# Output projection of the graph layer in split float32r products, with the bias added on TensorE and the ELU taken from PSUM on ScalarE

A Trainium2 kernel in raw Bass, reviewed for correctness before it was run.

## The reference

~~~python
import numpy as np
import jax
import jax.numpy as jnp
def _softmax(x, axis=-1):
    return jax.nn.softmax(x, axis=axis)
def _gelu(x):
    return jax.nn.gelu(x, approximate=True)
def _silu(x):
    return jax.nn.silu(x)
def _sigmoid(x):
    return jax.nn.sigmoid(x)
def _layernorm(x, axis=-1, eps=1e-05):
    m = jnp.mean(x, axis=axis, keepdims=True)
    v = jnp.var(x, axis=axis, keepdims=True)
    return (x - m) / jnp.sqrt(v + eps)
def _scatter_add(tgt, idx, src, axis=0):
    return tgt.at[idx].add(src)
def _segment_sum(src, seg, n):
    return jax.ops.segment_sum(src, seg, n)
kernel_name = 'mk_adj_ffn_d1_adj_r2_e5c3f9'
def setup_inputs(seed: int=0):
    np.random.seed(seed)
    _w = jnp.asarray
    def _rec_inputs():
        import jax
        import jax.numpy as jnp
        _gk = jax.random.key(seed)
        x = -0.0002928 + 1 * jax.random.normal(jax.random.fold_in(_gk, 1), (2048, 512), jnp.float32)
        _w = (1.0 + jnp.arange(2048, dtype=jnp.float32)) ** (-0.5)
        _w = _w / _w.mean()
        _pij = jnp.clip(0.0078125 * _w[:, None] * _w[None, :], 0.0, 1.0)
        _a = jax.random.uniform(jax.random.fold_in(_gk, 2), (2048, 2048)) < _pij
        _af = _a.astype(jnp.float32)
        adj = _af
        return (x, adj)
    x, adj = _rec_inputs()
    def _L0_gnn_setup():
        import jax, jax.numpy as jnp
        import numpy as np
        N = 2048
        D_IN = 512
        H = 16
        DH = D_IN // H
        ALPHA = 0.2
        MASK_VAL = -65500.0
        key = jax.random.key(seed)
        ks = jax.random.split(key, 7)
        x = jax.random.normal(ks[0], (N, D_IN), dtype=jnp.float32)
        adj = jax.random.randint(ks[1], (N, N), 0, 2).astype(jnp.float32)
        s = 1.0 / np.sqrt(D_IN)
        W_seq = jax.random.normal(ks[2], (D_IN, D_IN), dtype=jnp.float32) * s
        a1 = jax.random.normal(ks[3], (DH,), dtype=jnp.float32) / np.sqrt(DH)
        a2 = jax.random.normal(ks[4], (DH,), dtype=jnp.float32) / np.sqrt(DH)
        W_out = jax.random.normal(ks[5], (D_IN, D_IN), dtype=jnp.float32) * s
        b_out = jax.random.normal(ks[6], (D_IN,), dtype=jnp.float32) * 0.01
        return {'x': x, 'adj': adj, 'W_seq': W_seq, 'a1': a1, 'a2': a2, 'W_out': W_out, 'b_out': b_out}
    _L0_gnn_all = _L0_gnn_setup()
    _L0_gnn_in = {k: v for k, v in _L0_gnn_all.items() if k in ('W_seq', 'a1', 'a2', 'W_out', 'b_out')}
    del _L0_gnn_all
    def _L0_ffn_setup():
        import jax, jax.numpy as jnp
        import numpy as np
        NUM_EXPERTS = 8
        CAPACITY_FACTOR = 1.0
        key = jax.random.key(seed)
        k1, k2, k3, k4 = jax.random.split(key, 4)
        B, S, D, E, F = (8, 1024, 512, NUM_EXPERTS, 2048)
        x = jax.random.normal(k1, (B, S, D), dtype=jnp.float32)
        router_w = jax.random.normal(k2, (D, E), dtype=jnp.float32) * D ** (-0.5)
        w1 = jax.random.normal(k3, (E, D, F), dtype=jnp.float32) * D ** (-0.5)
        w2 = jax.random.normal(k4, (E, F, D), dtype=jnp.float32) * F ** (-0.5)
        return {'x': x, 'router_w': router_w, 'w1': w1, 'w2': w2}
    _L0_ffn_all = _L0_ffn_setup()
    _L0_ffn_in = {k: v for k, v in _L0_ffn_all.items() if k in ('router_w', 'w1', 'w2')}
    del _L0_ffn_all
    return {'x': x, 'adj': adj, 'L0_gnn_W_seq': _L0_gnn_in['W_seq'], 'L0_gnn_a1': _L0_gnn_in['a1'], 'L0_gnn_a2': _L0_gnn_in['a2'], 'L0_gnn_W_out': _L0_gnn_in['W_out'], 'L0_gnn_b_out': _L0_gnn_in['b_out'], 'L0_ffn_router_w': _L0_ffn_in['router_w'], 'L0_ffn_w1': _L0_ffn_in['w1'], 'L0_ffn_w2': _L0_ffn_in['w2']}
def reference(x, adj, L0_gnn_W_seq, L0_gnn_a1, L0_gnn_a2, L0_gnn_W_out, L0_gnn_b_out, L0_ffn_router_w, L0_ffn_w1, L0_ffn_w2):
    import jax
    import jax.numpy as jnp
    def _L0_gnn_ref(x, adj, W_seq, a1, a2, W_out, b_out):
        import jax, jax.numpy as jnp
        import numpy as np
        N = 2048
        D_IN = 512
        H = 16
        DH = D_IN // H
        ALPHA = 0.2
        MASK_VAL = -65500.0
        seq = (x @ W_seq).reshape(N, H, DH)
        score1 = jnp.einsum('nhd,d->hn', seq, a1)
        score2 = jnp.einsum('nhd,d->hn', seq, a2)
        scores = score1[:, :, None] + score2[:, None, :]
        scores = jax.nn.leaky_relu(scores, negative_slope=ALPHA)
        scores = scores + (1.0 - adj)[None, :, :] * MASK_VAL
        attn = jax.nn.softmax(scores, axis=-1)
        hidden = jnp.einsum('hij,jhd->ihd', attn, seq).reshape(N, D_IN)
        hidden = hidden @ W_out + b_out
        return jax.nn.elu(hidden)
    def _L0_ffn_ref(x, router_w, w1, w2):
        import jax, jax.numpy as jnp
        import numpy as np
        NUM_EXPERTS = 8
        CAPACITY_FACTOR = 1.0
        B, S, D = x.shape
        E = router_w.shape[1]
        T = B * S
        C = int(CAPACITY_FACTOR * T / E)
        x_flat = x.reshape(T, D)
        logits = x_flat @ router_w
        probs = jax.nn.softmax(logits, axis=-1)
        expert_idx = jnp.argmax(probs, axis=-1)
        gate = jnp.take_along_axis(probs, expert_idx[:, None], axis=1)[:, 0]
        onehot = jax.nn.one_hot(expert_idx, E, dtype=jnp.float32)
        pos_all = jnp.cumsum(onehot, axis=0) - 1.0
        pos = jnp.take_along_axis(pos_all, expert_idx[:, None], axis=1)[:, 0]
        pos = pos.astype(jnp.int32)
        keep = (pos < C).astype(x_flat.dtype)
        pos_c = jnp.clip(pos, 0, C - 1)
        expert_in = jnp.zeros((E, C, D), dtype=x_flat.dtype)
        expert_in = expert_in.at[expert_idx, pos_c].add(x_flat * keep[:, None])
        hidden = jax.nn.gelu(jnp.einsum('ecd,edf->ecf', expert_in, w1))
        expert_out = jnp.einsum('ecf,efd->ecd', hidden, w2)
        y = expert_out[expert_idx, pos_c] * (gate * keep)[:, None]
        return y.reshape(B, S, D)
    x = x + _L0_gnn_ref(_layernorm(x, axis=-1), adj, L0_gnn_W_seq, L0_gnn_a1, L0_gnn_a2, L0_gnn_W_out, L0_gnn_b_out)
    x = x + _L0_ffn_ref(_layernorm(x, axis=-1)[None], L0_ffn_router_w, L0_ffn_w1, L0_ffn_w2)[0]
    return x
_drawn_inputs = setup_inputs
def setup_inputs(seed=0):
    import zlib
    import numpy as np
    out = dict(_drawn_inputs(seed))
    spreads = {}
    factors = {'L0_gnn_b_out': 4.136}
    for name, (base, spread) in spreads.items():
        noise = np.random.default_rng([zlib.crc32(name.encode()), seed]).standard_normal(out[name].shape)
        drawn = base * np.exp(spread * noise) if base else spread * noise
        out[name] = jnp.asarray(drawn.astype(out[name].dtype))
    for name, factor in factors.items():
        out[name] = (out[name] * factor).astype(out[name].dtype)
    return out
~~~

## The kernel before

This version passed the check below.

Parts that the change does not touch are left out, as marked.

~~~python
from contextlib import ExitStack
import concourse.bass as bass
from concourse import mybir
ALU = mybir.AluOpType
ACT = mybir.ActivationFunctionType
AX = mybir.AxisListType
F32 = mybir.dt.float32
BF16 = mybir.dt.bfloat16
F16 = mybir.dt.float16
I32 = mybir.dt.int32
U8 = mybir.dt.uint8
F8 = mybir.dt.float8e4
U32 = mybir.dt.uint32
F32R = mybir.dt.float32r
P = 128
EPS = 1e-5
ALPHA = 0.2
LO = 2048.0
SHIFT = 256.0
STEEP = 2.0 ** 100
EDGE = 112.0
OFF = 4096
DVE_TILES = (2, 5, 8, 11, 14)
# ... lines 24 to 52 left out
def gnn_moe(nc, x, adj, W_seq, a1, a2, W_out, b_out, router_w, w1, w2, out):
    N, D = x.shape
    DH = a1.shape[0]
    H = D // DH
    E, _, F = w1.shape
    C = N // E
    T = N // P
    DK = D // P
    FT = F // P
    CT = C // P
    GP = FT // 2
    WC = 4
    FC = FT // WC
    DC = DH + 1
    VC = 2 * DC
    ROW = D + 4
    ACT_TILES = [j for j in range(T) if j not in DVE_TILES]
    ROW_LOADS = 4
    XB = 4
    NT, NM = 11, 8
    assert len(ACT_TILES) % NT == 0 and T % NM == 0
    s1T_dram = nc.dram_tensor("s1T_dram", (H, N), F32, kind="Internal").ap()
    slots_dram = nc.dram_tensor("slots_dram", (E * C, ROW), F32, kind="Internal").ap()
    with ExitStack() as ctx:
        def sem(name):
            return ctx.enter_context(nc.semaphore(name))
        CONST = 14336
        SIZE = 212608
        arena = ctx.enter_context(nc.sbuf_tensor("arena", [P, SIZE // 4], F32))
# ... lines 82 to 94 left out
        ARENA = 16512
# ... lines 96 to 104 left out
        AA = after("AA", [P, H, T, 2], F32)
# ... lines 106 to 130 left out
        MAIN = cursor[0]
# ... lines 132 to 150 left out
        wseq_sb = at(start_of["a_row0"], "wseq_sb", [P, DK, D], F32)
        w_score = after("w_score", [P, DK, 2 * H], F32)
        assert cursor[0] <= start_of["mask0"]
        x_in = [at(start_of["mask0"] + k * D * 4, f"x_in{k}", [P, D], F32) for k in range(XB)]
        HC = D // 2
        wcat_hi = at(start_of["above0"], "wcat_hi", [P, DK, 2, HC + H], F32R)
        wcat_lo = after("wcat_lo", [P, DK, 2, HC + H], F32R)
        xnT_hi = [after(f"xnT_hi{k}", [P, DK, P], F32R) for k in range(2)]
        xnT_lo = [after(f"xnT_lo{k}", [P, DK, P], F32R) for k in range(2)]
        assert cursor[0] <= start_of["hid"]
        s1T = at(start_of["mask0"], "s1T", [H, N], F32)
        assert cursor[0] + 6 * H * T * 4 <= SIZE
        sumB = [after(f"sumB{k}", [P, H, T], F32) for k in range(6)]
        rows = at(MAIN, "rows", [P, T, ROW], F32)
        heads = [after(f"heads{k}", [P, D], F32) for k in range(2)]
        headsT = [after(f"headsT{k}", [P, DK, P], F32) for k in range(2)]
        z = [after(f"z{k}", [P, D], F32) for k in range(2)]
        xn2 = [after(f"xn2_{k}", [P, D], F32) for k in range(2)]
        xn2T = [after(f"xn2T{k}", [P, DK, P], F32) for k in range(2)]
        assert cursor[0] <= start_of["hid"], (cursor[0], start_of["hid"])
        def parts(offset, name, shape):
            raw = at(offset, f"{name}_raw", shape, F32)
            lo = at(offset, f"{name}_lo", shape, F32R)
            return raw, after(f"{name}_hi", shape, F32R), lo
        W_BASE = SIZE - 2 * WC * 2 * FC * D * 4
        w2_raw, w2_hi, w2_lo = zip(*(parts(W_BASE + c * 2 * FC * D * 4, f"w2_{c}", [P, FC, D]) for c in range(WC)))
        w1_raw, w1_hi, w1_lo = zip(*(parts(W_BASE + (WC + c) * 2 * FC * D * 4, f"w1_{c}", [P, DK, F // WC]) for c in range(WC)))
        xT_hi = [at(CONST, "xT_hi0", [P, DK, C], F32R), after("xT_hi1", [P, DK, C], F32R)]
        xT_lo = [after(f"xT_lo{k}", [P, DK, C], F32R) for k in range(2)]
        h_raw, h_hi, h_lo = parts(cursor[0], "h", [P, FT, C])
        slot_rows = [after("slot_rows0", [P, ROW], F32)]
        slot_rows += [after(f"slot_rows{k}", [P, ROW], F32) for k in range(1, 2 * CT)]
        slot_xn = [after(f"slot_xn{k}", [P, D], F32) for k in range(CT)]
        y = [after(f"y{k}", [P, D], F32) for k in range(CT)]
        assert cursor[0] <= W_BASE, (cursor[0], W_BASE)
        ez = [at(start_of["scores"], "ez0", [P, D], F32), at(start_of["uu"], "ez1", [P, D], F32)]
        rt = [at(start_of["heads0"] + 512 * k, f"rt{k}", [P, T, E], F32) for k in range(8)]
        rt1 = [at(start_of["heads0"] + 4096 + 64 * k, f"rt1_{k}", [P, T], F32) for k in range(6)]
        cum_b = at(start_of["heads0"] + 4608, "cum_b", [P, T, E], BF16)
        oh_b = at(start_of["heads0"] + 4864, "oh_b", [P, T, E], BF16)
        ps = ctx.enter_context(nc.psum_tensor("ps", [P, 8, 512], F32))
        node_ps = ps[:, :, :].rearrange("p b (i c) -> p (b i) c", i=2)
# ... lines 193 to 203 left out
        seq_product, seq_ready = sem("seq_product"), sem("seq_ready")
        s1_turned, s1T_ready, s1T_out = sem("s1_turned"), sem("s1T_ready"), sem("s1T_out")
        bmax_ready, bmax_turned = sem("bmax_ready"), sem("bmax_turned")
        bdiag_ready, bmax_spread = sem("bdiag_ready"), sem("bmax_spread")
        var_ready, dev_ready = sem("var_ready"), sem("dev_ready")
        args_ready, exps_ready, factors_ready = sem("args_ready"), sem("exps_ready"), sem("factors_ready")
        a_row_in = [sem(f"a_row_in{k}") for k in range(2)]
        relu_ready, above_ready = sem("relu_ready"), sem("above_ready")
        mask_ready, mask_used = sem("mask_ready"), sem("mask_used")
        value_ready, table_ready = sem("value_ready"), sem("table_ready")
        head_summed, lo_ready, sums_free = sem("head_summed"), sem("lo_ready"), sem("sums_free")
        head_done = sem("head_done")
        post_in, rows_in = sem("post_in"), sem("rows_in")
        heads_ready, heads_turned, headsT_ready = sem("heads_ready"), sem("heads_turned"), sem("headsT_ready")
        proj_product, z_ready, ez_ready = sem("proj_product"), sem("z_ready"), sem("ez_ready")
        mean_ready, row_ready = sem("mean_ready"), sem("row_ready")
        xn2_ready, xn2_turned, xn2T_ready = sem("xn2_ready"), sem("xn2_turned"), sem("xn2T_ready")
        logit_product, logits_ready, x1_out = sem("logit_product"), sem("logits_ready"), sem("x1_out")
        top_gap, top_exp, onehot_ready = sem("top_gap"), sem("top_exp"), sem("onehot_ready")
        counts_ready, slots_ready, scattered = sem("counts_ready"), sem("slots_ready"), sem("scattered")
        token_number = sem("token_number")
        waited = sem("waited")
        w1_in, w2_in = ([sem(f"w{m}_in{c}") for c in range(WC)] for m in (1, 2))
        w_hi_ready, w_ready, w2_used = sem("w_hi_ready"), sem("w_ready"), sem("w2_used")
        xT_hi_ready, h_hi_ready = sem("xT_hi_ready"), sem("h_hi_ready")
        slot_in = [sem(f"slot_in{k}") for k in range(2)]
        sx_ready, sx_turned, xT_ready = sem("sx_ready"), sem("sx_turned"), sem("xT_ready")
        h_product, h_ready, y_product, y_ready = sem("h_product"), sem("h_ready"), sem("y_product"), sem("y_ready")
        y_out = [sem(f"y_out{c}") for c in range(CT)]
        def wait_apart(eng, sem, count):
            wait(eng, sem, count)
            if not isinstance(count, int):
                eng.sem_inc(waited, 1)
# ... lines 237 to 245 left out
        def _(sp):
# ... lines 247 to 250 left out
            def load(t, m):
                k = m % 2
                wait(sp, xn_ready, t - XB + 1)
                sp.dma_start(x_in[m][:], x[bass.ds(t * P, P), :]).then_inc(x_loaded[m], 16)
                wait(sp, deg_ready, t - 1)
                sp.dma_start(adj_in[k][:], adj[bass.ds(t * P, P), :]).then_inc(adj_loaded[k], 16)
            in_pairs(sp, T, XB, T, load, by=XB)
            sp.wait_ge(consts, 8)
# ... lines 259 to 265 left out
            def load_a(h, k):
                wait(sp, mask_ready, (h - 1) * T)
                sp.dma_start(a_row[k][:], s1T_dram[bass.ds(h, 1), :].broadcast_to([P, N])).then_inc(a_row_in[k], 16)
            in_pairs(sp, H, 2, H, load_a)
            sp.dma_start(wout_sb[:], W_out.rearrange("(k p) n -> p k n", p=P)).then_inc(post_in, 16)
            sp.dma_start(bout_bc[:], b_out.rearrange("(o d) -> o d", o=1).broadcast_to([P, D])).then_inc(post_in, 16)
            sp.wait_ge(head_summed, 2 * H)
            sp.wait_ge(head_done, H)
            for q in range(ROW_LOADS):
                n = T // ROW_LOADS
                sp.dma_start(rows[:, q * n:(q + 1) * n, 0:D],
                             x[q * n * P:(q + 1) * n * P, :].rearrange("(t p) d -> p t d", p=P)).then_inc(rows_in, 16)
            def load_w1(e, c):
                sp.dma_start(w1_raw[c][:], w1[bass.ds(e, 1), :, c * (F // WC):(c + 1) * (F // WC)]
                             .rearrange("o (k p) f -> p (o k) f", p=P)).then_inc(w1_in[c], 16)
            def load_w2(e, c):
                sp.dma_start(w2_raw[c][:], w2[bass.ds(e, 1), c * FC * P:(c + 1) * FC * P, :]
                             .rearrange("o (k p) d -> p (o k) d", p=P)).then_inc(w2_in[c], 16)
            for c in range(WC):
                load_w1(0, c)
            load_w2(0, WC - 1)
            def store(t, k):
                sp.wait_ge(row_ready, t + 1)
                sp.dma_start(out[bass.ds(t * P, P), :], rows[:, bass.ds(t, 1), 0:D].rearrange("p o d -> p (o d)")).then_inc(x1_out, 16)
            in_pairs(sp, T, 2, T, store)
            sp.wait_ge(heads_ready, T)
            for c in range(WC - 1):
                load_w2(0, c)
            def load_slots(e, k):
                for c in range(CT):
                    wait(sp, y_out[c], 16 * (e - 1))
                for c in range(CT):
                    sp.dma_start(slot_rows[CT * k + c][:], slots_dram[bass.ds(e * C + c * P, P), :]).then_inc(slot_in[k], 16)
            sp.wait_ge(scattered, 16 * T)
            load_slots(0, 0)
            load_slots(1, 1)
            def refill(e, k, more=True):
                for c in range(WC):
                    sp.wait_ge(h_product, (e - 1) * GP + (c + 1) * (GP // WC))
                    load_w1(e, c)
                for c in range(WC):
                    if c < WC - 1:
                        sp.wait_ge(w2_used, (e - 1) * (WC - 1) + c + 1)
                    else:
                        sp.wait_ge(y_product, e * CT)
# ... lines 311 to 321 left out
        def _(pool):
            pool.memset(ident[:], 0.0).then_inc(pool_step, 1)
            pool.memset(ones_b[:], 1.0).then_inc(consts, 1)
            pool.memset(ones[:], 1.0).then_inc(consts, 1)
# ... lines 326 to 330 left out
            pool.wait_ge(consts, 3)
            pool.tensor_copy(ident_b[:], ident[:]).then_inc(consts, 1)
            pool.affine_select(out=earlier_b[:], in_=ones_b[:], compare_op=ALU.is_gt, fill=0.0, base=0,
                               pattern=[[1, P]], channel_multiplier=-1).then_inc(consts, 1)
# ... lines 335 to 338 left out
            for i in range(2, 4):
                times_a(pool, i).then_inc(wa_products, 1)
            pool.wait_ge(rows_in, 16 * ROW_LOADS)
            pool.iota(rows[:].bitcast(I32)[:, :, D + 1], pattern=[[P, T]], base=0, channel_multiplier=1).then_inc(token_number, 1)
            pool.wait_ge(token_number, 1)
            pool.wait_ge(slots_ready, 1)
            pool.wait_ge(row_ready, T)
            for t in range(T):
                pool.indirect_dma_start(slots_dram, bass.IndirectOffsetOnAxis(slot_i[:, t:t + 1], 0), rows[:, t, :], None,
                                        bounds_check=E * C - 1, oob_is_err=False).then_inc(scattered, 16)
            pool.wait_ge(x1_out, 16 * T)
            for e in range(E):
                for c in range(CT):
                    n = e * CT + c
                    pool.wait_ge(y_ready, n + 1)
                    pool.indirect_dma_start(out, bass.IndirectOffsetOnAxis(slot_rows[n % (2 * CT)][:].bitcast(U32)[:, D + 1:D + 2], 0),
                                            y[c][:], None, bounds_check=N - 1, oob_is_err=False).then_inc(y_out[c], 16)
            for c in range(CT):
                pool.wait_ge(y_out[c], 16 * E)
        @block.scalar
        def _(act):
            act.wait_ge(wseq_in, 16)
            act.activation(wcat_hi[:, :, :, 0:HC], wseq_sb[:].rearrange("p k (g c) -> p k g c", c=HC), ACT.Copy).then_inc(wseq_hi_ready, 1)
            def prepare(t, m):
                k, q = m % 2, 1 - m % 2
                if live(t, 0, T):
                    wait(act, adj_turned1, t - 1)
                    act.wait_ge(adj_loaded[k], (t // 2 + 1) * 16 if isinstance(t, int) else (t - k) * 8 + 16)
                    act.activation(adj_b[k][:], adj_in[k][:], ACT.Copy, accum_out=deg[:, k:k + 1]).then_inc(deg_ready, 1)
                    act.wait_ge(centered, t + 1)
                    wait(act, xn_turned, t - 1)
                    act.activation(xn[k][:], x_in[m][:], ACT.Identity, bias=mean[:, k:k + 1]).then_inc(xn_ready, 1)
                if live(t, 1, T):
                    act.wait_ge(xn_turned, t)
                    wait(act, seq_product, t - 2)
                    act.activation(xnT_hi[q][:].rearrange("p a b -> p (a b)"), ps[:, q, :], ACT.Copy).then_inc(xnT_hi_ready, 1)
                    act.wait_ge(adj_turned0, t)
                    act.activation(adjT[:, 0:T // 2, bass.ds((t - 1) * P, P)],
                                   ps[:, 4, :].bitcast(BF16).rearrange("p (j i) -> p j i", i=P), ACT.Copy).then_inc(adjT_half0, 1)
                if live(t, 3, T):
                    act.wait_ge(seq_product, t - 2)
                    act.activation(seq[:, bass.ds(t - 3, 1), :].rearrange("p o (g c) -> p (o g) c", g=2), ps[:, 2 + 4 * q:4 + 4 * q, 0:HC], ACT.Copy)
                    act.activation(scores[:, bass.ds(t - 3, 1), :].rearrange("p o (g h) -> p (o g) h", g=2),
                                   ps[:, 2 + 4 * q:4 + 4 * q, HC:HC + H], ACT.Copy).then_inc(seq_ready, 1)
            in_pairs(act, T, XB, T + 3, prepare, by=XB)
            act.wait_ge(var_ready, 1)
            act.activation(newton[1][:], newton[0][:], ACT.Sqrt).then_inc(dev_ready, 1)
            for g in range(4):
                act.wait_ge(s1_turned, g + 1)
                act.activation(s1T[:, g * 512:(g + 1) * 512], ps[0:H, g, :], ACT.Copy).then_inc(s1T_ready, 1)
            act.wait_ge(args_ready, 1)
            act.activation(sumB[2][:], sumB[0][:], ACT.Exp).then_inc(exps_ready, 1)
            act.activation(sumB[3][:], sumB[0][:], ACT.Exp, scale=ALPHA).then_inc(exps_ready, 1)
            act.wait_ge(args_ready, 3)
            act.activation(AA[:, :, :, 0], sumB[4][:], ACT.Exp, scale=1.0 - ALPHA).then_inc(exps_ready, 1)
            act.activation(AA[:, :, :, 1], sumB[5][:], ACT.Exp, scale=ALPHA - 1.0).then_inc(exps_ready, 1)
            def evacuate_low(h):
                wait(act, head_done, h)
                for half in range(2):
                    act.wait_ge(head_summed, h * 2 + half + 1)
                    s = slice(half * T // 2, (half + 1) * T // 2)
                    act.activation(both[:, s, :], node_ps[:, s, VC:2 * VC], ACT.Copy, scale=1.0 / LO).then_inc(lo_ready, 1)
            def head(h, k):
                for n, j in enumerate(ACT_TILES):
                    if n == 0:
                        act.wait_ge(a_row_in[k], (h // 2 + 1) * 16 if isinstance(h, int) else (h - k) * 8 + 16)
                        act.wait_ge(value_ready, h + 1)
                    wait_apart(act, mask_ready, (h if n >= NT else h - 1) * T + ACT_TILES[n - NT] + 1)
                    act.activation(relus[n % NT][:], a_row[k][:], ACT.Relu, scale=STEEP, bias=steep_now[:, k, j:j + 1],
                                   saturate=False).then_inc(relu_ready, 1)
                    if n == 3 and live(h, 1, H):
                        evacuate_low(h - 1)
            head(0, 0)
            with act.Fori(0, (H - 2) // 2) as i:
                head(i * 2 + 1, 1)
                head(i * 2 + 2, 0)
            head(H - 1, 1)
            evacuate_low(H - 1)
            def post(t, k):
                q = 1 - k
                if live(t, 0, T):
                    act.wait_ge(heads_turned, t + 1)
                    wait(act, proj_product, t - 1)
                    act.activation(headsT[k][:].rearrange("p a b -> p (a b)"), ps[:, k, :], ACT.Copy).then_inc(headsT_ready, 1)
                if live(t, 5, T):
                    act.wait_ge(xn2_turned, t - 4)
                    wait(act, logit_product, t - 6)
                    act.activation(xn2T[q][:].rearrange("p a b -> p (a b)"), ps[:, 4 + q, :], ACT.Copy).then_inc(xn2T_ready, 1)
                if live(t, 3, T):
                    act.wait_ge(z_ready, t - 2)
                    wait(act, row_ready, t - 4)
                    act.activation(ez[q][:], z[q][:], ACT.Exp).then_inc(ez_ready, 1)
                if live(t, 4, T):
                    act.wait_ge(mean_ready, t - 3)
                    wait(act, xn2_turned, t - 5)
                    act.activation(xn2[k][:], ez[k][:], ACT.Identity, bias=mean[:, k:k + 1]).then_inc(xn2_ready, 1)
                    act.activation(rows[:, bass.ds(t - 4, 1), 0:D].rearrange("p o d -> p (o d)"), ez[k][:], ACT.Copy).then_inc(row_ready, 1)
            in_pairs(act, T, 8, T + 7, post)
            act.wait_ge(var_ready, 2)
            act.activation(newton[1][:], newton[0][:], ACT.Sqrt).then_inc(dev_ready, 1)
            act.wait_ge(top_gap, 1)
            act.activation(rt[1][:], rt[0][:], ACT.Exp).then_inc(top_exp, 1)
            def turn_slots(e, k):
                for c in range(CT):
                    act.wait_ge(sx_turned, e * CT + c + 1)
                    act.activation(xT_hi[k][:, :, c * P:(c + 1) * P],
                                   ps[:, 6 + c, :].rearrange("p (a b) -> p a b", b=P), ACT.Copy).then_inc(xT_hi_ready, 1)
            def first_part(hi, raw, loaded, e):
                act.wait_ge(loaded, e * 16 + 16)
                act.activation(hi[:], raw[:], ACT.Copy).then_inc(w_hi_ready, 1)
            def expert(e, k, more):
                for g in range(GP):
                    act.wait_ge(h_product, e * GP + g + 1)
# ... lines 452 to 471 left out
        def _(dve):
# ... lines 473 to 475 left out
            def negative_mean(src, k, t, used, count, ready):
                st = stats[:, k, :]
                steps.done(dve.bn_stats(st, src))
                wait(dve, used, count)
                dve.tensor_scalar(mean[:, k:k + 1], st[:, 1:2], st[:, 4:5], -0.5, ALU.add, ALU.mult).then_inc(ready, 1)
                copy(tile_stats[:, bass.ds(t, 1), :].rearrange("p o c -> p (o c)"), st)
            def inverse_deviation(st, nth):
# ... lines 483 to 486 left out
                steps.done(dve.tensor_tensor(b[:], b[:], b[:], ALU.mult))
                dve.scalar_tensor_tensor(out=a[:], in0=b[:], scalar=0.25, in1=a[:], op0=ALU.mult, op1=ALU.add).then_inc(var_ready, 1)
                dve.wait_ge(dev_ready, nth)
                steps.done(dve.reciprocal(rstd[:], newton[1][:]))
# ... lines 491 to 503 left out
            def prepare(t, m):
                k, q = m % 2, 1 - m % 2
                if live(t, 0, T):
                    dve.wait_ge(x_loaded[m], (t // XB + 1) * 16 if isinstance(t, int) else (t - m) * (16 // XB) + 16)
                    negative_mean(x_in[m][:], k, t, xn_ready, t - 1, centered)
                    if isinstance(t, int) and t == 0:
# ... lines 510 to 575 left out
            def weigh(h):
                dve.wait_ge(sums_free, h * 2 + 4)
                b4 = both[:].rearrange("p t (b c) -> p t b c", b=2)
                A = AA[:, bass.ds(h, 1), :, :].rearrange("p o t b -> p (o t) b").unsqueeze(3).broadcast_to([P, T, 2, DC])
                steps.done(dve.tensor_tensor(b4, b4, A, ALU.mult))
                dve.tensor_tensor(hid[:, :, bass.ds(h, 1), :].rearrange("p t o c -> p t (o c)"), b4[:, :, 0, :], b4[:, :, 1, :],
                                  ALU.add).then_inc(head_done, 1)
            dve.sem_inc(sums_free, 2)
            dve.wait_ge(slot_init_out, 16)
# ... lines 585 to 591 left out
            def head(h, k):
                def compare(d):
                    j = DVE_TILES[d]
                    dve.tensor_scalar(above[d][:], a_row[k][:], neg_b[:, bass.ds(h, 1), j:j + 1].rearrange("p o q -> p (o q)"),
                                      EDGE, ALU.is_gt, ALU.mult).then_inc(above_ready, 1)
                dve.wait_ge(a_row_in[k], (h // 2 + 1) * 16 if isinstance(h, int) else (h - k) * 8 + 16)
                compare(0)
                r = d = 0
                for j in range(T):
                    if j < NM:
                        wait(dve, mask_used, h * T + j + 1 - NM)
                    else:
                        dve.wait_ge(mask_used, h * T + j + 1 - NM)
# ... lines 605 to 633 left out
            combine(H - 1)
            weigh(H - 1)
            dve.wait_ge(head_done, H)
            dve.wait_ge(post_in, 32)
            def post(t, k):
                q = 1 - k
                if live(t, 7, T):
                    dve.wait_ge(logit_product, t - 6)
                    copy(logits[:, bass.ds(t - 7, 1), :].rearrange("p o e -> p (o e)"), ps[:, 6 + q, 0:E]).then_inc(logits_ready, 1)
                if live(t, 0, T):
                    hd = hid[:, bass.ds(t, 1), :, :].rearrange("p o h c -> p (o h) c")
                    steps.done(dve.reciprocal(rden[:, k, :], hd[:, :, DH]))
                    wait(dve, heads_turned, t - 1)
                    dve.tensor_tensor(heads[k][:].rearrange("p (h c) -> p h c", c=DH), hd[:, :, 0:DH],
                                      rden[:, k, :].unsqueeze(2).broadcast_to([P, H, DH]), ALU.mult).then_inc(heads_ready, 1)
                if live(t, 3, T):
                    dve.wait_ge(proj_product, t - 2)
                    dve.tensor_tensor(z[q][:], ps[:, 2 + q, :], bout_bc[:], ALU.add).then_inc(z_ready, 1)
                if live(t, 4, T):
                    if isinstance(t, int) and t == 4:
                        dve.wait_ge(rows_in, 16 * ROW_LOADS)
                    row = rows[:, bass.ds(t - 4, 1), 0:D].rearrange("p o d -> p (o d)")
                    dve.wait_ge(ez_ready, t - 3)
                    steps.done(dve.tensor_scalar(ez[k][:], ez[k][:], 1.0, -1.0, ALU.min, ALU.add))
                    steps.done(dve.scalar_tensor_tensor(out=ez[k][:], in0=z[k][:], scalar=0.0, in1=ez[k][:], op0=ALU.max, op1=ALU.add))
                    steps.done(dve.tensor_tensor(ez[k][:], row, ez[k][:], ALU.add))
                    negative_mean(ez[k][:], k, t - 4, xn2_ready, t - 5, mean_ready)
            in_pairs(dve, T, 8, T + 7, post, steps, 5)
            dve.wait_ge(logits_ready, T)
            dve.wait_ge(heads_turned, T)
            dve.wait_ge(consts, 8)
            inverse_deviation(tile_stats, 2)
            steps.done(dve.tensor_tensor(newton[0][:], tile_stats[:, :, 1], tile_stats[:, :, 4], ALU.add))
            dve.tensor_scalar(rows[:, :, D + 2], newton[0][:], 0.5, None, ALU.mult)
            dve.tensor_copy(rows[:, :, D + 3], rstd[:])
            steps.done(dve.tensor_tensor(logits[:], logits[:], rstd[:].unsqueeze(2).broadcast_to([P, T, E]), ALU.mult))
            top = rt1[0]
            steps.done(dve.tensor_reduce(top[:], logits[:], AX.X, ALU.max))
            top_all = top[:].unsqueeze(2).broadcast_to([P, T, E])
            dve.tensor_tensor(rt[0][:], logits[:], top_all, ALU.subtract).then_inc(top_gap, 1)
            dve.tensor_copy(first8[:], first8_i[:])
            dve.tensor_copy(rank8[:], rank8_i[:])
            steps.done(dve.tensor_tensor(rt[2][:], logits[:], top_all, ALU.is_equal))
# ... lines 677 to 700 left out
            def norm_slots(e, k):
                dve.wait_ge(slot_in[k], (e // 2 + 1) * 16 * CT if isinstance(e, int) else (e - k) * 8 * CT + 16 * CT)
                for c in range(CT):
                    wait(dve, sx_turned, (e - 1) * CT + c + 1)
                    r = slot_rows[CT * k + c]
                    dve.tensor_scalar(slot_xn[c][:], r[:, 0:D], r[:, D + 2:D + 3], r[:, D + 3:D + 4], ALU.subtract, ALU.mult).then_inc(sx_ready, 1)
            def second_part(lo, raw, hi, count):
                dve.wait_ge(w_hi_ready, count)
                dve.tensor_tensor(lo[:], raw[:], hi[:].bitcast(F32), ALU.subtract).then_inc(w_ready, 1)
            def turn_slots(e, k):
                for c in range(CT):
                    s = slice(c * P, (c + 1) * P)
                    dve.wait_ge(xT_hi_ready, e * CT + c + 1)
                    dve.tensor_tensor(xT_lo[k][:, :, s], ps[:, 6 + c, :].rearrange("p (a b) -> p a b", b=P),
                                      xT_hi[k][:, :, s].bitcast(F32), ALU.subtract).then_inc(xT_ready, 1)
            def expert(e, k, more):
                for g in range(GP):
                    pair = slice(2 * g, 2 * g + 2)
                    dve.wait_ge(h_hi_ready, e * GP + g + 1)
                    dve.tensor_tensor(h_lo[:, pair, :], h_raw[:, pair, :], h_hi[:, pair, :].bitcast(F32), ALU.subtract).then_inc(h_ready, 1)
                    if g % 2 == 0:
                        second_part(w2_lo[g // 2], w2_raw[g // 2], w2_hi[g // 2], e * 2 * WC + WC + g // 2 + 1)
# ... lines 723 to 728 left out
                for c in range(CT):
                    dve.wait_ge(y_product, e * CT + c + 1)
                    wait(dve, y_out[c], e * 16)
                    r = slot_rows[CT * k + c]
                    dve.scalar_tensor_tensor(out=y[c][:], in0=ps[:, 4 + c, :], scalar=r[:, D:D + 1], in1=r[:, 0:D],
# ... lines 734 to 746 left out
        def _(pe):
            pe.wait_ge(consts, 8)
            pe.wait_ge(wseq_in, 16)
            def turn(dst_bank, src, ready):
                for d in range(DK):
                    ins = pe.transpose(ps[:, dst_bank, d * P:(d + 1) * P], src[:, d * P:(d + 1) * P], ident[:])
                ins.then_inc(ready, 1)
            def product(dst, a_hi, a_lo, b_hi, b_lo, first, last):
                for n, (a, b) in enumerate(((a_hi, b_hi), (a_hi, b_lo), (a_lo, b_hi))):
                    ins = pe.matmul(dst, a, b, start=first and n == 0, stop=last and n == 2, skip_group_check=True)
                return ins
            def prepare(t, k):
                q = 1 - k
                if live(t, 1, T):
                    pe.wait_ge(xn_ready, t)
                    wait(pe, xnT_ready, t - 2)
                    turn(q, xn[q], xn_turned)
                    pe.wait_ge(adjb_ready, t)
                    for half, (left, turned) in enumerate(((adjT_half0, adj_turned0), (adjT_half1, adj_turned1))):
                        wait(pe, left, t - 1)
                        bank = ps[:, 4 + half, :].bitcast(BF16)
                        for j in range(T // 2):
# ... lines 769 to 771 left out
                if live(t, 2, T):
                    if isinstance(t, int) and t == 2:
                        pe.wait_ge(wseq_ready, 1)
                    pe.wait_ge(xnT_ready, t - 1)
                    wait(pe, seq_ready, t - 3)
                    if isinstance(t, int) and t == 2:
                        pe.wait_ge(w_score_ready, 1)
# ... lines 779 to 787 left out
            pe.wait_ge(bmax_ready, 1)
            pe.transpose(ps[0:H, 4, 0:P], bmax[:], ident[:]).then_inc(bmax_turned, 1)
            for g in range(4):
                for t in range(4 * g, 4 * g + 4):
                    ins = pe.transpose(ps[0:H, g, (t % 4) * P:(t % 4 + 1) * P], scores[:, t, 0:H], ident[:])
                ins.then_inc(s1_turned, 1)
                if g == 0:
                    pe.wait_ge(bdiag_ready, 1)
                    pe.matmul(ps[:, 5, 0:H], ones[:], bdiag[:], start=True, stop=True).then_inc(bmax_spread, 1)
            pe.wait_ge(s1T_ready, 4)
            pe.wait_ge(value_ready, 1)
            with pe.Fori(0, H // 2) as i:
                for k in range(2):
# ... lines 801 to 803 left out
                    for half, j in ((b, a + c) for a in range(0, T, 2) for b in range(2) for c in range(2)):
# ... lines 805 to 809 left out
                            cols = slice(n * P, (n + 1) * P)
                            ins = pe.matmul(node_ps[:, n, 0:2 * VC], masks[j % NM][:, cols].bitcast(F8), tb[:, j, 0:2 * VC],
                                            start=(j == 0 and n % 2 == 0), stop=False, skip_group_check=True)
                            if n == T - 1:
                                ins.then_inc(mask_used, 1)
                            ins = pe.matmul(node_ps[:, n, 0:2 * VC].rearrange("p (b c) -> p b c", b=2)[:, :, DC:VC],
                                            adjT[:, j, cols].bitcast(F8), tb[:, j, 2 * VC:3 * VC].rearrange("p (b c) -> p b c", b=2),
                                            start=False, stop=(j == T - 1), skip_group_check=True)
                        if j == T - 1:
                            ins.then_inc(head_summed, 1)
            pe.wait_ge(post_in, 32)
            pe.wait_ge(sums_free, 2 * H + 2)
            def post(t, k):
                q = 1 - k
                if live(t, 2, T):
                    pe.wait_ge(headsT_ready, t - 1)
                    wait(pe, z_ready, t - 3)
                    for d in range(DK):
                        ins = pe.matmul(ps[:, 2 + k, :], headsT[k][:, d, :], wout_sb[:, d, :], start=(d == 0), stop=(d == DK - 1))
                    ins.then_inc(proj_product, 1)
                if live(t, 6, T):
                    pe.wait_ge(xn2T_ready, t - 5)
                    wait(pe, logits_ready, t - 7)
                    for d in range(DK):
                        ins = pe.matmul(ps[:, 6 + k, 0:E], xn2T[k][:, d, :], router_sb[:, d, :], start=(d == 0), stop=(d == DK - 1))
                    ins.then_inc(logit_product, 1)
                if live(t, 0, T):
                    pe.wait_ge(heads_ready, t + 1)
                    wait(pe, headsT_ready, t - 1)
                    turn(k, heads[k], heads_turned)
                if live(t, 5, T):
                    pe.wait_ge(xn2_ready, t - 4)
                    wait(pe, xn2T_ready, t - 6)
                    turn(4 + q, xn2[q], xn2_turned)
            in_pairs(pe, T, 8, T + 7, post)
            pe.wait_ge(onehot_ready, 1)
            counts = ps[:, 0, 0:T * E]
            pe.matmul(counts, earlier_b[:], oh_b[:].rearrange("p t e -> p (t e)"), start=True, stop=False)
            pe.matmul(counts, ones_b[:], cum_b[:].rearrange("p t e -> p (t e)"), start=False, stop=True).then_inc(counts_ready, 1)
            def turn_slots(e):
                for c in range(CT):
                    pe.wait_ge(sx_ready, e * CT + c + 1)
                    wait(pe, xT_ready, (e - 1) * CT + c + 1)
                    turn(6 + c, slot_xn[c], sx_turned)
            def expert(e, k, more):
                pe.wait_ge(xT_ready, e * CT + CT)
                for g in range(GP):
                    c = g * WC // GP
                    if g % (GP // WC) == 0:
                        pe.wait_ge(w_ready, e * 2 * WC + c + 1)
                    wait(pe, h_ready, e * GP + g - 3)
                    for f in range(2 * g, 2 * g + 2):
                        cols = slice((f - c * FC) * P, (f - c * FC + 1) * P)
# ... lines 863 to 868 left out
                for f in range(FT):
                    w = f // FC
                    if f % FC == 0:
                        pe.wait_ge(w_ready, e * 2 * WC + WC + w + 1)
                    if f % 2 == 0:
                        pe.wait_ge(h_ready, e * GP + f // 2 + 1)
                    for c in range(CT):
                        if f == 0:
                            wait(pe, y_ready, (e - 1) * CT + c + 1)
                        s = slice(c * P, (c + 1) * P)
                        ins = product(ps[:, 4 + c, :], h_hi[:, f, s], h_lo[:, f, s], w2_hi[w][:, f % FC, :], w2_lo[w][:, f % FC, :],
# ... lines 880 to 893 left out
_INS = ["x", "adj", "L0_gnn_W_seq", "L0_gnn_a1", "L0_gnn_a2", "L0_gnn_W_out", "L0_gnn_b_out",
        "L0_ffn_router_w", "L0_ffn_w1", "L0_ffn_w2"]
def kernel(**inputs):
# ... lines 897 to 902 left out
    for name in _INS:
        a = _np.ascontiguousarray(inputs[name])
        arrays[f"in_{name}_dram"] = a
        args.append(nc.dram_tensor(f"in_{name}_dram", a.shape, _mybir.dt.from_np(a.dtype), kind="ExternalInput").ap())
    out = nc.dram_tensor("out_0_dram", inputs["x"].shape, _mybir.dt.float32, kind="ExternalOutput").ap()
# ... lines 908 to 911 left out
~~~

## The change

The change replaces the fp32 output projection by three float32r products of high and low parts, as the kernel already does for its sequence and expert products. ScalarE rounds the turned heads, `W_out`, the bias and the identity to float32r, and VectorE forms the remainders, writing those of `W_out` and the bias in place. The bias joins the same PSUM group through two identity matmuls. ScalarE then takes `Relu(x)` and `Relu(-x)` straight from PSUM, so that VectorE has only one add and one fused step left per tile for the ELU and the residual.

~~~diff
--- before.py
+++ after.py
@@ -162,19 +162,28 @@
         assert cursor[0] + 6 * H * T * 4 <= SIZE
         sumB = [after(f"sumB{k}", [P, H, T], F32) for k in range(6)]
         rows = at(MAIN, "rows", [P, T, ROW], F32)
         heads = [after(f"heads{k}", [P, D], F32) for k in range(2)]
-        headsT = [after(f"headsT{k}", [P, DK, P], F32) for k in range(2)]
-        z = [after(f"z{k}", [P, D], F32) for k in range(2)]
+        headsT_hi = [after(f"headsT_hi{k}", [P, DK, P], F32R) for k in range(2)]
+        headsT_lo = [after(f"headsT_lo{k}", [P, DK, P], F32R) for k in range(2)]
         xn2 = [after(f"xn2_{k}", [P, D], F32) for k in range(2)]
         xn2T = [after(f"xn2T{k}", [P, DK, P], F32) for k in range(2)]
         assert cursor[0] <= start_of["hid"], (cursor[0], start_of["hid"])
+        wout_lo = at(start_of["wout_sb"], "wout_lo", [P, DK, D], F32R)
+        bout_lo = at(start_of["bout_bc"], "bout_lo", [P, D], F32R)
+        wout_hi = at(start_of["tables0"], "wout_hi", [P, DK, D], F32R)
+        bout_hi = after("bout_hi", [P, D], F32R)
+        ident_r = after("ident_r", [P, P], F32R)
+        above_0 = [after(f"above_0_{k}", [P, D], F32) for k in range(2)]
+        below_0 = [after(f"below_0_{k}", [P, D], F32) for k in range(2)]
+        post_end = cursor[0]
         def parts(offset, name, shape):
             raw = at(offset, f"{name}_raw", shape, F32)
             lo = at(offset, f"{name}_lo", shape, F32R)
             return raw, after(f"{name}_hi", shape, F32R), lo
         W_BASE = SIZE - 2 * WC * 2 * FC * D * 4
         w2_raw, w2_hi, w2_lo = zip(*(parts(W_BASE + c * 2 * FC * D * 4, f"w2_{c}", [P, FC, D]) for c in range(WC)))
+        assert post_end <= W_BASE + WC * 2 * FC * D * 4
         w1_raw, w1_hi, w1_lo = zip(*(parts(W_BASE + (WC + c) * 2 * FC * D * 4, f"w1_{c}", [P, DK, F // WC]) for c in range(WC)))
         xT_hi = [at(CONST, "xT_hi0", [P, DK, C], F32R), after("xT_hi1", [P, DK, C], F32R)]
         xT_lo = [after(f"xT_lo{k}", [P, DK, C], F32R) for k in range(2)]
         h_raw, h_hi, h_lo = parts(cursor[0], "h", [P, FT, C])
@@ -215,8 +224,9 @@
         head_done = sem("head_done")
         post_in, rows_in = sem("post_in"), sem("rows_in")
         heads_ready, heads_turned, headsT_ready = sem("heads_ready"), sem("heads_turned"), sem("headsT_ready")
         proj_product, z_ready, ez_ready = sem("proj_product"), sem("z_ready"), sem("ez_ready")
+        wout_hi_ready, wout_ready, headsT_hi_ready = sem("wout_hi_ready"), sem("wout_ready"), sem("headsT_hi_ready")
         mean_ready, row_ready = sem("mean_ready"), sem("row_ready")
         xn2_ready, xn2_turned, xn2T_ready = sem("xn2_ready"), sem("xn2_turned"), sem("xn2T_ready")
         logit_product, logits_ready, x1_out = sem("logit_product"), sem("logits_ready"), sem("x1_out")
         top_gap, top_exp, onehot_ready = sem("top_gap"), sem("top_exp"), sem("onehot_ready")
@@ -282,15 +292,14 @@
                 sp.dma_start(w2_raw[c][:], w2[bass.ds(e, 1), c * FC * P:(c + 1) * FC * P, :]
                              .rearrange("o (k p) d -> p (o k) d", p=P)).then_inc(w2_in[c], 16)
             for c in range(WC):
                 load_w1(0, c)
-            load_w2(0, WC - 1)
             def store(t, k):
                 sp.wait_ge(row_ready, t + 1)
                 sp.dma_start(out[bass.ds(t * P, P), :], rows[:, bass.ds(t, 1), 0:D].rearrange("p o d -> p (o d)")).then_inc(x1_out, 16)
             in_pairs(sp, T, 2, T, store)
             sp.wait_ge(heads_ready, T)
-            for c in range(WC - 1):
+            for c in range(WC):
                 load_w2(0, c)
             def load_slots(e, k):
                 for c in range(CT):
                     wait(sp, y_out[c], 16 * (e - 1))
@@ -413,27 +422,35 @@
                 head(i * 2 + 1, 1)
                 head(i * 2 + 2, 0)
             head(H - 1, 1)
             evacuate_low(H - 1)
+            act.wait_ge(post_in, 32)
+            act.activation(wout_hi[:], wout_sb[:], ACT.Copy)
+            act.activation(bout_hi[:], bout_bc[:], ACT.Copy)
+            act.activation(ident_r[:], ident[:], ACT.Copy).then_inc(wout_hi_ready, 1)
             def post(t, k):
                 q = 1 - k
                 if live(t, 0, T):
                     act.wait_ge(heads_turned, t + 1)
                     wait(act, proj_product, t - 1)
-                    act.activation(headsT[k][:].rearrange("p a b -> p (a b)"), ps[:, k, :], ACT.Copy).then_inc(headsT_ready, 1)
+                    act.activation(headsT_hi[k][:].rearrange("p a b -> p (a b)"), ps[:, k, :], ACT.Copy).then_inc(headsT_hi_ready, 1)
                 if live(t, 5, T):
                     act.wait_ge(xn2_turned, t - 4)
                     wait(act, logit_product, t - 6)
                     act.activation(xn2T[q][:].rearrange("p a b -> p (a b)"), ps[:, 4 + q, :], ACT.Copy).then_inc(xn2T_ready, 1)
                 if live(t, 3, T):
-                    act.wait_ge(z_ready, t - 2)
-                    wait(act, row_ready, t - 4)
-                    act.activation(ez[q][:], z[q][:], ACT.Exp).then_inc(ez_ready, 1)
+                    act.wait_ge(proj_product, t - 2)
+                    act.activation(above_0[q][:], ps[:, 2 + q, :], ACT.Relu)
+                    act.activation(below_0[q][:], ps[:, 2 + q, :], ACT.Relu, scale=-1.0).then_inc(z_ready, 1)
                 if live(t, 4, T):
                     act.wait_ge(mean_ready, t - 3)
                     wait(act, xn2_turned, t - 5)
                     act.activation(xn2[k][:], ez[k][:], ACT.Identity, bias=mean[:, k:k + 1]).then_inc(xn2_ready, 1)
                     act.activation(rows[:, bass.ds(t - 4, 1), 0:D].rearrange("p o d -> p (o d)"), ez[k][:], ACT.Copy).then_inc(row_ready, 1)
+                if live(t, 3, T):
+                    act.wait_ge(z_ready, t - 2)
+                    wait(act, row_ready, t - 4)
+                    act.activation(ez[q][:], below_0[q][:], ACT.Exp, scale=-1.0).then_inc(ez_ready, 1)
             in_pairs(act, T, 8, T + 7, post)
             act.wait_ge(var_ready, 2)
             act.activation(newton[1][:], newton[0][:], ACT.Sqrt).then_inc(dev_ready, 1)
             act.wait_ge(top_gap, 1)
@@ -645,21 +662,26 @@
                     steps.done(dve.reciprocal(rden[:, k, :], hd[:, :, DH]))
                     wait(dve, heads_turned, t - 1)
                     dve.tensor_tensor(heads[k][:].rearrange("p (h c) -> p h c", c=DH), hd[:, :, 0:DH],
                                       rden[:, k, :].unsqueeze(2).broadcast_to([P, H, DH]), ALU.mult).then_inc(heads_ready, 1)
+                if isinstance(t, int) and t == 1:
+                    dve.wait_ge(wout_hi_ready, 1)
+                    dve.tensor_tensor(wout_lo[:], wout_sb[:], wout_hi[:].bitcast(F32), ALU.subtract)
+                    dve.tensor_tensor(bout_lo[:], bout_bc[:], bout_hi[:].bitcast(F32), ALU.subtract).then_inc(wout_ready, 1)
+                if live(t, 1, T):
+                    dve.wait_ge(headsT_hi_ready, t)
+                    dve.tensor_tensor(headsT_lo[q][:].rearrange("p a b -> p (a b)"), ps[:, q, :],
+                                      headsT_hi[q][:].rearrange("p a b -> p (a b)").bitcast(F32), ALU.subtract).then_inc(headsT_ready, 1)
                 if live(t, 3, T):
-                    dve.wait_ge(proj_product, t - 2)
-                    dve.tensor_tensor(z[q][:], ps[:, 2 + q, :], bout_bc[:], ALU.add).then_inc(z_ready, 1)
+                    if isinstance(t, int) and t == 3:
+                        dve.wait_ge(rows_in, 16 * ROW_LOADS)
+                    dve.wait_ge(z_ready, t - 2)
+                    dve.tensor_tensor(above_0[q][:], rows[:, bass.ds(t - 3, 1), 0:D].rearrange("p o d -> p (o d)"), above_0[q][:], ALU.add)
                 if live(t, 4, T):
-                    if isinstance(t, int) and t == 4:
-                        dve.wait_ge(rows_in, 16 * ROW_LOADS)
-                    row = rows[:, bass.ds(t - 4, 1), 0:D].rearrange("p o d -> p (o d)")
                     dve.wait_ge(ez_ready, t - 3)
-                    steps.done(dve.tensor_scalar(ez[k][:], ez[k][:], 1.0, -1.0, ALU.min, ALU.add))
-                    steps.done(dve.scalar_tensor_tensor(out=ez[k][:], in0=z[k][:], scalar=0.0, in1=ez[k][:], op0=ALU.max, op1=ALU.add))
-                    steps.done(dve.tensor_tensor(ez[k][:], row, ez[k][:], ALU.add))
+                    steps.done(dve.scalar_tensor_tensor(out=ez[k][:], in0=ez[k][:], scalar=-1.0, in1=above_0[k][:], op0=ALU.add, op1=ALU.add))
                     negative_mean(ez[k][:], k, t - 4, xn2_ready, t - 5, mean_ready)
-            in_pairs(dve, T, 8, T + 7, post, steps, 5)
+            in_pairs(dve, T, 8, T + 7, post, steps, 3)
             dve.wait_ge(logits_ready, T)
             dve.wait_ge(heads_turned, T)
             dve.wait_ge(consts, 8)
             inverse_deviation(tile_stats, 2)
@@ -821,13 +843,16 @@
             pe.wait_ge(sums_free, 2 * H + 2)
             def post(t, k):
                 q = 1 - k
                 if live(t, 2, T):
+                    if isinstance(t, int) and t == 2:
+                        pe.wait_ge(wout_ready, 1)
                     pe.wait_ge(headsT_ready, t - 1)
                     wait(pe, z_ready, t - 3)
                     for d in range(DK):
-                        ins = pe.matmul(ps[:, 2 + k, :], headsT[k][:, d, :], wout_sb[:, d, :], start=(d == 0), stop=(d == DK - 1))
-                    ins.then_inc(proj_product, 1)
+                        product(ps[:, 2 + k, :], headsT_hi[k][:, d, :], headsT_lo[k][:, d, :], wout_hi[:, d, :], wout_lo[:, d, :], d == 0, False)
+                    pe.matmul(ps[:, 2 + k, :], ident_r[:], bout_hi[:], start=False, stop=False, skip_group_check=True)
+                    pe.matmul(ps[:, 2 + k, :], ident_r[:], bout_lo[:], start=False, stop=True, skip_group_check=True).then_inc(proj_product, 1)
                 if live(t, 6, T):
                     pe.wait_ge(xn2T_ready, t - 5)
                     wait(pe, logits_ready, t - 7)
                     for d in range(DK):
~~~

## The check

The check is the build for the chip, then a run in the instruction-level simulator with its race detector on. The run must end, and the outputs must be finite and agree with the reference within bounds. The ways it can end:

A. it passes
B. a data race: two accesses to the same memory (SBUF, PSUM or DRAM) that nothing orders, a PSUM bank conflict among them
C. a semaphore race: a wait that different increments can meet, or an increment or clear that is not ordered with a wait and can change what the wait sees
D. deadlock or hang: instructions wait on each other for ever, whether the build finds the cycle, the simulator stops, or the run times out
E. NaN or inf turns up in an output or on the way
F. wrong values: finite, but they differ from the reference by more than the check allows
G. a read of memory that was never written or still holds another tile's data, or an access out of bounds
H. the build refuses the kernel: no space, an operand or instruction that the hardware rules do not allow, or a check of the builder such as low-precision accumulation
I. the chip stops the program with an error

## The review, before the run

Trips are numbered by `t`, with T = 16.

**New buffers over old ones.**
- `wout_hi`, `bout_hi` and `ident_r` take 10752 bytes from `tables0`. They are written after `evacuate_low(H - 1)`, which waits for `head_summed` 2H, so PE has read the last table.
- With 198 two-byte columns and 16 tiles, two tables are 12672 bytes, so these three should stay inside them.
- `above_0` and `below_0` reach +18944. Their first write follows `proj_product`, hence `heads_ready`, hence `weigh(H - 1)`; a dead `both` behind the tables would be safe.
- W_BASE is 81536, and the new assert keeps `post_end` at or below 147072, where the w1 weights start. The position of `tables0` is not shown, so this deserves the least trust.
- All w2 loads now follow `store`, which ends on `row_ready` T. That implies `mean_ready` T (`above_0` read) and `proj_product` T (`wout_hi`, `ident_r` read). Nothing in the post phase waits for `w2_in[3]`.
- `wout_lo` and `bout_lo` overwrite the DMA targets after `wout_hi_ready`. Both ACT and DVE have waited for `post_in` 32.

**headsT and banks 0/1.**
- ACT writes `headsT_hi[k]` after `proj_product` t-1, which covers tile t-2. That product needed `headsT_ready`, so DVE's read of the old high part is also over.
- DVE writes `headsT_lo[q]` after `headsT_hi_ready` t, whose producer had waited for `proj_product` t-2.
- PE refills the bank after `headsT_ready` t-1, now the later of the two reads.

**Banks 2/3.** Only ACT reads them. `z_ready` is on the second Relu and ACT runs in order, so `wait(pe, z_ready, t - 3)` covers both reads. Parity holds: tile t-3 lies in bank 2+q.

**above_0, below_0, ez.**
- ACT rewrites `above_0[q]` for tile t-3. Tile t-5 was read by DVE before its mean, and ACT waited for `mean_ready` t-4 on the previous trip.
- The VectorE page warns that program order alone does not make a same-engine read-after-write safe. DVE's add into `above_0` is read one trip later, with a `steps.done` between them: the reciprocal on trip 4, or the fused step of the previous trip.
- ACT waits on its own `z_ready` before reading `below_0`.
- `ez[q]` is guarded by `row_ready` t-4.
- ACT rewrites `rows` after the mean, so after DVE's early read. `rows_in` is now awaited at t == 3.

**Counts.** DVE has three `steps.done` per trip: reciprocal, fused step and `bn_stats`. This matches the change from 5 to 3. Each changed or added semaphore has one incrementing engine: ACT for `z_ready`, `headsT_hi_ready` and `wout_hi_ready`; DVE for `headsT_ready` and `wout_ready`.

**Deadlock.** DVE trip t waits for the Relus of ACT trip t, which stand before ACT's wait on `mean_ready`. Those Relus need PE trip t, which needs `heads_ready` t+1, issued earlier in the same DVE trip, and `headsT_ready` t-1 from the trip before. The Exp for tile t-4 was done on ACT trip t-1. No cycle remains. The drain trips hold too: DVE gives `headsT_ready` T at t = T and PE uses it at T+1.

**PSUM group.** `start` is set only for d = 0, n = 0. `stop` is set on the `bout_lo` matmul. Each matmul fills one 512-column bank, within the one-bank limit of the PSUM page.

**Numerics.** The ELU is relu(x) + exp(-relu(-x)) - 1, which is right on both sides of zero. The identity is exact in float32r and `bout_bc` is the same on all partitions, so the bias is right. The missing lo·lo term is also missing in the sequence product that already passes. A flipped expert choice is possible but unlikely.

**Reuse afterwards.** `rt1`, `cum_b` and `oh_b` now lie over `headsT_hi0`, which has the size of the old `headsT0`. DVE reaches them after `logits_ready` T, behind every projection.

Chances: A 0.82, B 0.06, C 0.01, D 0.02, E 0.01, F 0.03, G 0.01, H 0.03, I 0.01.
Forecast: A

## The result

The version passed the check.

## Why

The check passed, so the build accepted the kernel and the race detector found no unordered access in that run. The printed lines give the order at the places named below; the position of `tables0` is not among them.

**Banks 0 and 1.** Each turned tile now has two readers: ACT for `headsT_hi`, then DVE for `headsT_lo`. DVE waits with `dve.wait_ge(headsT_hi_ready, t)`, so the two reads do not meet. PE reuses the bank after `wait(pe, headsT_ready, t - 1)`, and `headsT_ready` has moved to the DVE subtraction, the later read. Had ACT kept incrementing `headsT_ready`, PE could have multiplied by an unfinished `headsT_lo`.

**Order of the post trip.** DVE's trip t holds `dve.wait_ge(z_ready, t - 2)` and, further down, the mean that raises `mean_ready` to t-3. ACT's trip t holds the two Relus first, and `act.wait_ge(mean_ready, t - 3)` after them. So ACT gives DVE `z_ready` before it waits on DVE. With the Relus below that wait, ACT would wait for a mean which DVE gives only after those Relus: a hang from t = 4, the first trip with both blocks (not run). The Exp may stand below it, because DVE's `dve.wait_ge(ez_ready, t - 3)` needs tile t-4, which ACT finished on the trip before.

**Banks 2 and 3.** ACT is the only reader. `z_ready` sits on the second Relu, so PE's `wait(pe, z_ready, t - 3)` covers both. An increment on the first Relu would have left the second read open.

**Pair buffers.** `above_0[q]` is rewritten for tile t-3. ACT passed `mean_ready` t-4 on the trip before, and that mean follows DVE's last read for tile t-5. `ez[q]` keeps its `wait(act, row_ready, t - 4)`. The early read of `rows` is covered because `rows_in` is now awaited at `t == 3`.

**Step count.** A full trip has three `steps.done`: the reciprocal, the fused step and `bn_stats`. `in_pairs(dve, T, 8, T + 7, post, steps, 3)` agrees. A count left at 5 would have failed the assert `steps.n == per` in `in_pairs` while the kernel is traced (not run).

**Space.** `headsT_hi` and `headsT_lo` have the combined size of the old `headsT` and `z`, so `xn2` stays where it was. The new buffers at `tables0` may reach up to 147072, the base of w1, by `assert post_end <= W_BASE + WC * 2 * FC * D * 4`. That range includes the last w2 slot, so the assert alone would not keep the early `load_w2(0, WC - 1)` off the scratch; whether they overlap is not shown. That load now follows `store`, which waits for `row_ready` up to T, behind every projection.

**Numbers.** `start` is true only for d = 0, n = 0, and `stop` falls on the `bout_lo` matmul. `row + relu(x) + exp(-relu(-x)) - 1` is the ELU and residual on both signs. The Exp argument is never positive, so the old `ALU.min` clamp is not needed.

The evidence does not settle how near the error came to the bound, whether any token changed expert, or how much of the old tables the new buffers cover.

## On a chip

The pass does not show that ScalarE and TensorE on a chip round float32r as the simulator does, on which the high and low split rests; nothing shown covers this. The page "ScalarE: Activation LUTs" of the Trainium skill reports an `exp` error of up to 187 ULP over [-10,10], computed from the tables, so the ELU, and with it a token's expert choice near a tie, could differ slightly from the reference.

## The review in hindsight

The forecast of A was right. Two steps decided it.

The first was the deadlock trace: "Those Relus need PE trip t, which needs `heads_ready` t+1, issued earlier in the same DVE trip". It followed the new `z_ready` edge from DVE through ACT and PE and back, and used the fact that the Relus precede ACT's wait on `mean_ready`. A look at the semaphore counts alone would not have shown that the order matters.

The second was bank reuse: "PE refills the bank after `headsT_ready` t-1, now the later of the two reads". It checked that the increment had moved with the last reader.

The review named the place of `tables0` as the least trusted point. Its size estimate could not prove the layout, but it read the new assert and, in the next bullet, checked what the moved w2 loads now wait for.

One small gap: it treated `wout_lo` over `wout_sb` as an ordering question only. The in-place subtraction also needs input and output at the same addresses, which `at(start_of["wout_sb"], "wout_lo", [P, DK, D], F32R)` gives, with the same shape and element size.

## What to carry to other kernels

When a second engine begins to read a PSUM bank, check that the two engines' reads are ordered with each other, since two reads of one bank can collide too, and that the semaphore which frees the bank now sits on the last read. When work moves from one engine to another inside a pipelined trip, write down each engine's waits in code order and look for a cycle: here the Relus work because they come before the wait on `mean_ready`. When scratch is placed over a later phase's buffers, list the early loads into that range and check that each now waits for the last use of the scratch.
